# A change to a kernel

A Trainium2 kernel in Tile. Each change is traced through the code before it is run; then its result is given, and at the end why.

## The inputs

From the reference program:

~~~python
kernel_name = 'mk_conv_preact_d4_conv_nhwc16_321fe6'
~~~

The reference program's inputs, by name, type and shape:

~~~text
x: float32 [1024, 16, 16, 16]
L0_conv_core0: float32 [1, 16, 16, 16]
L0_conv_core1: float32 [16, 16, 16, 16]
L0_conv_core2: float32 [16, 16, 16, 1]
L1_conv_conv1_w: float32 [16, 1, 3, 3]
L1_conv_conv1_b: float32 [16]
L1_conv_conv2_w: float32 [16, 1, 3, 3]
L1_conv_conv2_b: float32 [16]
L1_conv_fc0_w: float32 [128, 48]
L1_conv_fc0_b: float32 [128]
L1_conv_fc1_w: float32 [16, 128]
L1_conv_fc1_b: float32 [16]
L2_conv_filters: float32 [3, 3, 16, 16]
L2_conv_bias: float32 [16]
L3_conv_conv1_w: float32 [16, 1, 3, 3]
L3_conv_conv1_b: float32 [16]
L3_conv_conv2_w: float32 [16, 1, 3, 3]
L3_conv_conv2_b: float32 [16]
L3_conv_fc0_w: float32 [128, 48]
L3_conv_fc0_b: float32 [128]
L3_conv_fc1_w: float32 [16, 128]
L3_conv_fc1_b: float32 [16]
~~~

## The kernel

This version passes the check below. Parts that the changes do not touch are left out, as marked.

~~~python
from collections import defaultdict
from contextlib import ExitStack
import concourse.bass as bass
import concourse.tile as tile
from concourse import mybir
from concourse._compat import with_exitstack
from concourse.masks import make_identity
F32 = mybir.dt.float32
BF16 = mybir.dt.bfloat16
AF = mybir.ActivationFunctionType
ALU = mybir.AluOpType
AX = mybir.AxisListType
ENG = mybir.EngineType
ORDERED = {ENG.PE, ENG.DVE, ENG.Activation, ENG.Pool, ENG.SP}
PSUM = bass.MemoryType.PSUM
B, S, C = 1024, 16, 16
P = 128
NB = 512
NCH = B // NB
NL = 32
HID = 128
GN_EPS = 1e-5
ALIVE = 0.1
TERMS = [
# ... lines 25 to 34 left out
XPATS = [(0, 1), (2, None), (None, 0), (1, 2)]
# ... lines 36 to 50 left out
TRIPLES = [
# ... lines 52 to 56 left out
NSLOT = 24
def triple(wo):
    k, w = divmod(3 * wo, S)
    if w >= S - 2:
        n = 2 if w == S - 1 else 3
        return n, 12 + 3 * n
    return w % 2, 6 * k + 3 * (w % 2)
def channel(q, k, g):
    return 12 * q + 3 * ((k - g) % 4) + k
@with_exitstack
def conv_preact_kernel(ctx: ExitStack, tc: tile.TileContext, a: dict, out: bass.AP):
    nc = tc.nc
    V, A, G, T = nc.vector, nc.scalar, nc.gpsimd, nc.tensor
    ctx.enter_context(tc.manual_schedule(engines=ORDERED))
    const = ctx.enter_context(tc.tile_pool(name="const", bufs=1))
    big = ctx.enter_context(tc.tile_pool(name="big", bufs=1))
    dram = ctx.enter_context(tc.tile_pool(name="dram", bufs=1, space=bass.MemoryType.DRAM))
    XN = [big.tile([P, NL, NB], F32, tag=f"xn{i}", name=f"xn{i}") for i in range(2)]
    xf = [
        [dram.tile([8, 4, P, NB], F32, tag=f"xf{l}_{n}", name=f"xf{l}_{n}") for n in range(NCH)]
        for l in range(5)
    ]
    xf[3] = xf[2]
    xr = [dram.tile([2, S, P, NB], F32, tag=f"xr{n}", name=f"xr{n}") for n in range(NCH)]
    pool = {}
    def stage(es, sb, ps):
        for key, sizes, kw in (("sb", sb, {}), ("ps", ps, {"space": PSUM})):
            p = es.enter_context(
                tc.tile_pool(name=f"{key}{len(pool)}", bufs=1, reuse_waits="tile", **kw)
            )
            pool[key] = p, sizes
        pool[len(pool)] = None
    def work(shape, tag, name, dt=F32):
        p, sizes = pool["sb"]
        return p.tile(shape, dt, tag=tag, name=name, bufs=sizes[tag])
    def bank(shape, tag, name):
        p, sizes = pool["ps"]
        return p.tile(shape, F32, tag=tag, name=name, bufs=sizes[tag])
    def psum(shape, name):
        return bank(shape, shared[0], name)
    flip, on_vector, shared = [0], [False], ["m"]
    def evac(dst, src):
        flip[0] ^= 1
        if flip[0] and not on_vector[0]:
            A.copy(dst, src)
        else:
            V.tensor_copy(dst, src)
    ident = const.tile([P, P], F32, tag="ident", name="ident")
    make_identity(nc, ident)
    def cst(name, shape, dt=F32):
        return const.tile(shape, dt, tag=name, name=name)
# ... lines 108 to 120 left out
        rows = slice(64 * hf, 64 * hf + 64)
# ... lines 122 to 155 left out
    def nca_weights(pre, room):
        L = {}
        fz = dram.tile([3, S + 2, HID], F32, tag=pre + "fz", name=pre + "fz")
        L["wy"] = wy = dram.tile([3, 4, 2, S, NSLOT, HID], F32, tag=pre + "wy", name=pre + "wy")
        L["pack"] = dram.tile([P, 833], F32, tag=pre + "pk", name=pre + "pk")
        flat = room.rearrange("p n b -> p (n b)")
        def tmp(rows, line, lo, n):
            return flat[0:rows, NB * line + lo : NB * line + lo + n]
        fc0n, fc1n = tmp(HID, 0, 0, 48), tmp(16, 0, 64, HID)
# ... lines 165 to 167 left out
        fs = tmp(96, 5, 0, S * HID)
# ... lines 169 to 205 left out
        def dense0():
            pt = psum([16, 3, HID], pre + "pt")
            for s in range(3):
                T.transpose(pt[:, s], fc0n[:, 16 * s : 16 * s + 16], ident)
            evac(fc0t, pt.rearrange("p s k -> p (s k)"))
            G.dma_start(
                fz[:, 1 : S + 1].rearrange("s h k -> h s k"), fc0t.rearrange("p (s k) -> p s k", s=3)
            )
            G.dma_start(fz[:, 0], zero[0:3])
            G.dma_start(fz[:, S + 1], zero[0:3])
        def bias_lines():
            pf = psum([48, 3 * HID], pre + "pf")
            T.matmul(pf, ones, fc0t, start=True, stop=True)
            V.tensor_scalar(fcb, pf, cb, None, ALU.mult)
        def bias_rows():
            pb = psum([HID, 256], pre + "pb")
            for s in range(3):
                T.matmul(
                    pb, fcb[:, HID * s : HID * s + HID], ind[:, s], start=s == 0, stop=s == 2
                )
            V.tensor_scalar(pk[:, 513:769], pb, b0, None, ALU.add)
        def dense1():
            pt = psum([P, 16], pre + "pt1")
            T.transpose(pt, fc1n, ident[0:16, 0:16])
            V.memset(pk[:, 769:833], 0.0)
            for par in range(2):
                evac(pk[:, 769 + 48 * par : 785 + 48 * par], pt)
        def xpats():
            xw = pk[:, 0:512].rearrange("p (n k) -> p n k", n=4)
            for n, pat in enumerate(XPATS):
                for v, s in enumerate(pat):
                    if s is not None:
                        G.dma_start(xw[16 * v : 16 * v + 16, n], fz[s, 1 : S + 1])
            for g in range(1, 4):
                G.dma_start(pk[32 * g : 32 * g + 32, 0:513], pk[0:32, 0:513])
            G.dma_start(L["pack"], pk)
        def taps():
            for n, terms in enumerate(TERMS):
                for s, kw in terms:
                    rows = slice(32 * s, 32 * s + 3)
                    V.tensor_copy(tk[rows, n], tc3[rows, :, kw])
            for s in range(3):
                for kh in range(3):
                    G.dma_start(
                        fs[32 * s + kh : 32 * s + kh + 1],
                        fz[s, 2 - kh : 18 - kh].rearrange("h k -> (h k)").unsqueeze(0),
                    )
# ... lines 253 to 272 left out
        def slots(n, i):
            return [6 * k + 3 * n + i for k in range(3)] if n < 2 else [12 + 3 * n + i]
        turn = [0]
        def fold(n):
            steps = []
            for f in range(2):
                uses = []
                for m, pats in enumerate(TRIPLES):
                    for i, pat in enumerate(pats):
                        over = m == 2 and i > 0 or m == 3 and i > 1
                        if over == bool(f):
                            for v in range(2):
                                if pat[v] == n:
                                    ks = range(3) if m < 2 else [m - 2]
                                    uses += zip(ks, slots(m, i), [v] * 3)
                if not uses:
                    continue
                e = fold_e[turn[0]]
                turn[0] ^= 1
                def half(a2, f=f, e=e):
                    pe = psum([P, NB], pre + "pe")
                    for hh in range(2):
                        h0 = NB * (2 * hh + a2)
                        T.matmul(
                            pe[64 * hh : 64 * hh + 36], tp[:, n, f], fs[:, h0 : h0 + NB],
                            start=True, stop=True,
                        )
                    for hh in range(2):
                        rows = slice(64 * hh, 64 * hh + 36)
                        evac(e[rows, NB * a2 : NB * a2 + NB], pe[rows])
                def send(e=e, uses=uses):
                    for k, s, v in uses:
                        for hh in range(2):
                            r0 = 64 * hh + 12 * k
                            G.dma_start(
                                wy.rearrange("q g v h s k -> v s (q g) h k")[
                                    v, s, :, 8 * hh : 8 * hh + 8
                                ],
                                e[r0 : r0 + 12].rearrange("p (h k) -> p h k", h=8),
                            )
                steps += [lambda half=half: half(0), lambda half=half: half(1), send]
            return steps
        steps = [inputs, dense0, bias_lines, bias_rows, dense1, taps, order, xpats]
        return L, steps + [x for n in range(len(TERMS)) for x in fold(n)]
    b2 = cst("b2", [P, 1])
    convw = cst("convw", [P, 448])
    def conv_weights():
        room = work([P, 2, NB], "t4", "convn").rearrange("p a b -> p (a b)")
        fn = room[:, 0:384].rearrange("p (y w o) -> p y w o", y=3, w=8)
        hn = room[:, 384:400]
        fw = convw[:, 0:384].rearrange("p (y w o v) -> p y w o v", y=3, w=4, v=2)
        hw = convw[:, 384:448].rearrange("p (e o v) -> p e o v", e=2, v=2)
        V.memset(room[:, 0:400], 0.0)
        V.memset(hw, 0.0)
        f = a["L2_conv_filters"]
        with nc.allow_non_contiguous_dma(reason="weights"):
            for w in range(8):
                for kw in range(3):
                    if 0 <= w + kw - 1 < 8:
                        wi = w + kw - 1
                        G.dma_start(
                            fn[32 * (wi // 2) + wi % 2 : 32 * (wi // 2) + 32 : 2, :, w],
                            f[:, kw].rearrange("y i o -> i y o"),
                        )
            for wh in range(2):
                for y in range(3):
                    r0 = 64 * wh + 16 * y
                    G.dma_start(hn[r0 : r0 + 16], f[y, 2 - 2 * wh])
            for m in range(4):
                for v in range(2):
                    G.dma_start(
                        b2[32 * m + v : 32 * m + 32 : 2], a["L2_conv_bias"].unsqueeze(1)
                    )
        def spread():
            for y in range(3):
                V.tensor_copy(fw[:, y], fn[:, y].rearrange("p (w v) o -> p w o v", v=2))
            for wh in range(2):
                rows = slice(64 * wh, 64 * wh + 64)
                for e in range(2):
                    V.tensor_copy(hw[rows, e, :, 1 - wh], hn[rows])
                V.memset(hw[64 * wh : 64 * wh + 16, 1], 0.0)
        return spread
    g_dram = dram.tile([2, 4, 2, 2 * S, S, P], F32, tag="g_dram", name="g_dram")
    c_dram = dram.tile([2, 16, 512], F32, tag="c_dram", name="c_dram")
    m_dram = dram.tile([16, P, 2, NB], F32, tag="m_dram", name="m_dram")
    PRODUCTS = [
        (4, (0, 0), {(1, 0): 1, (1, 1): -1}),
        (3, (1, 0), {(0, 0): 1, (1, 0): 1}),
        (5, (1, 1), {(0, 1): 1, (0, 0): -1}),
        (0, (0, 1), {(0, 1): 1, (1, 1): 1}),
        (6, 0, {(0, 0): 1, (1, 1): 1}),
        (2, 1, {(1, 1): 1}),
        (1, 2, {(0, 0): 1}),
    ]
    MIXED = [(4, 2, 3, 1), (5, 0, 1, 1), (6, 0, 3, 1), (2, 2, 0, -1), (1, 1, 3, -1)]
    def part_tile(p):
        flat = XN[p % 2].rearrange("p n b -> p (n b)")
        x = flat[:, 0:8192].rearrange("p (b t n i) -> p b t n i", b=2, t=4, n=2)
        e = flat[:, 8192:14336].rearrange("p (k t i) -> p k t i", k=3, t=4)
        return x, e
    mr = XN[0].rearrange("p n b -> p (n b)")[:, 14336:16384].rearrange("p (k n i) -> p k n i", k=2, n=2)
    def train_setup(room):
        c1t = room[0:16, 0:4096].rearrange("p (h i w a k) -> p h i w a k", h=2, i=S, w=4, a=2)
        ra = [room[0:16, 4096 + 512 * a2 : 4608 + 512 * a2].rearrange("p (s m b f) -> p s m b f", s=2, m=2, b=2) for a2 in range(2)]
        c0 = room[0:16, 5888:6144].rearrange("p (i o) -> p i o", o=S)
        c1n = work([P, 2, NB], "t4", "core1")[:, 0].rearrange("p (t f) -> p t f", t=2)
        r = work([P, NB], "n", "cores")
# ... lines 380 to 390 left out
        def cores():
            for h in range(2):
                for i2 in range(0, S, 4):
                    pt = bank([16, 4, P], "w", "pc1")
                    for j in range(4):
                        T.transpose(pt[:, j], c1n[:, h, 16 * (i2 + j) : 16 * (i2 + j) + 16], ident)
                    A.copy(c1t[:, h, i2 : i2 + 4].rearrange("p i w a k -> p i (w a k)"), pt)
            pt = bank([16, 2, P], "w", "pc0")
            for t in range(2):
                T.transpose(pt[:, t], c0n[:, t], ident)
# ... lines 401 to 405 left out
        def sums():
            c = c0.rearrange("p (b s t) o -> p s b (t o)", b=2, s=2)
            for a2 in range(2):
                G.memset(ra[a2], 0.0)
                G.tensor_copy(ra[a2][:, :, a2], c)
                G.dma_start(c_dram[a2], ra[a2].rearrange("p s m b f -> p (s m b f)"))
            st0["R"] = work([P, 2, 256], "R", "R")
            for g in range(4):
                G.dma_start(
                    st0["R"][32 * g : 32 * g + 32].rearrange("p s f -> p (s f)"),
                    c_dram.rearrange("a k f -> (a k) f"),
                )
        def gs(h, ih, o, ni, tag):
            if (h, ih, o) not in st0:
                if ih:
                    g = work([P, 2, NB], "t4", "g")
# ... lines 422 to 426 left out
            g, i2 = st0[h, ih, o]
            pg = bank([P, ni, 8, S], tag, "pg")
            for j in range(ni):
                T.matmul(
                    pg[:, j], c1t[:, h, 8 * ih + i2 + j].rearrange("p w a k -> p (w a k)"),
                    c2[:, P * o : P * o + P], start=True, stop=True,
                )
            A.copy(
                g[:, :, 16 * i2 : 16 * (i2 + ni)].rearrange("p o (j i) -> p j o i", j=ni), pg
            )
            st0[h, ih, o][1] += ni
            if i2 + ni == 8:
                nc.sync.dma_start(
                    g_dram[ih, 2 * h : 2 * h + 2, :, :, 8 * o : 8 * o + 8].rearrange(
                        "w v k o f -> (w v k) o f"
                    ),
                    g,
                )
        def all_gs(ih, tag):
            return [
                (1, lambda h=h, o=o: gs(h, ih, o, 4, tag)) for h in range(2) for o in range(2) for _ in range(2)
            ]
        return [cores, sums] + all_gs(0, "w"), all_gs(1, "m")
    def line_sum(parts, name, own, dear=False):
        st = {}
        def first():
            if own:
                st["t"] = parts[0]()
                return add(parts[1])()
            st["t"] = work([P, 2, NB], "t4", name)
            V.tensor_tensor(st["t"], parts[0](), parts[1](), ALU.add)
        def add(p):
            return lambda: V.tensor_tensor(st["t"], st["t"], p(), ALU.add)
        def last():
            st["s"] = work([P, NB], "s", name + "s")
            V.tensor_tensor(st["s"], st["t"][:, 0], st["t"][:, 1], ALU.add)
        x = 1.2 if dear else 0.0
        return st, [(1.2 + 2 * x, first)] + [(1.2 + x, add(p)) for p in parts[2:]] + [(0.8, last)]
    def squares(X, l0, n, on_act):
        def piece(l):
            def go():
                q = work([P, 2, NB], "t4", "sq")
                if on_act:
                    A.activation(q, X[:, l : l + 2], AF.Square)
                else:
                    V.tensor_tensor(q, X[:, l : l + 2], X[:, l : l + 2], ALU.mult)
                return q
            return go
        return [piece(l) for l in range(l0, l0 + n, 2)]
    def each(X, l0, n, m, op):
        def piece(l):
            def go():
                part = X[:, l : l + 2]
                V.tensor_tensor(part, part, m().unsqueeze(1).broadcast_to([P, 2, NB]), op)
            return (1.2, go)
        return [piece(l) for l in range(l0, l0 + n, 2)]
    def by_rows(steps):
        return [steps[8 * wh + h] for h in range(8) for wh in range(2)]
    def held(st, q=0):
        def copy():
            st["m", q] = work([P, NB], "s", "m")
            A.copy(st["m", q], st["p"])
        return (0, copy)
    def woven(steps, *more):
        out = []
        for i, step in enumerate(steps):
            out.append(step)
            out += [(0, x) if callable(x) else x for n, x in more if n == i + 1]
        return out
    def rstd(st, rows=slice(0, P)):
        def root():
            st["t"] = work([P, NB], "s", "t")
            A.activation(st["t"][rows], st["ve"][rows], AF.Sqrt)
        def newton():
            ve, t = st["ve"][rows], st["t"][rows]
            st["r"] = work([P, NB], "n", "r")
            r = st["r"][rows]
            V.reciprocal(r, t)
            V.tensor_tensor(t, r, r, ALU.mult)
            V.tensor_tensor(t, t, ve, ALU.mult)
            V.tensor_scalar(t, t, -0.5, 1.5, ALU.mult, ALU.add)
            V.tensor_tensor(r, r, t, ALU.mult)
        return [2, root, 3, (6, newton)]
    def norm_lines(X, on_act=True):
        parts = [lambda l=l: X[:, l : l + 2] for l in range(0, NL, 2)]
        s1, steps = line_sum(parts, "s1", False)
        s2, more = line_sum(squares(X, 0, NL, on_act), "s2", True, not on_act)
        st = {}
        def mean():
            st["p"] = psum([P, NB], "pmean")
            T.matmul(st["p"], gm_wc, s1["s"], start=True, stop=True)
        def var():
            st["v"] = psum([P, NB], "pvar")
            T.matmul(st["v"], gm_wc, s2["s"], start=True, stop=True)
        def keep():
            st["ve"] = work([P, NB], "n", "ve")
            V.tensor_scalar(st["ve"], st["v"], GN_EPS, None, ALU.add)
        steps = steps + [5, mean, 2, held(st), 2] + each(X, 0, NL, lambda: st["m", 0], ALU.subtract)
        steps += more + [5, var, 2, keep] + rstd(st)
        return steps + by_rows(each(X, 0, NL, lambda: st["r"], ALU.mult))
    def parts_cw(X, on_act):
        st = {}
        N = defaultdict(list)
        for q in range(4):
# ... lines 531 to 537 left out
            def mean_q(s1=s1):
                st["p"] = psum([P, NB], "pmean")
                T.matmul(st["p"], gm_cw, s1["s"], start=True, stop=True)
            def var_q(rows=rows, s2=s2):
                st["v"] = psum([P, NB], "pvar")
                T.matmul(
                    st["v"][rows], gv_cw.rearrange("p f j -> p (f j)"), s2["s"],
                    start=True, stop=True,
                )
            def keep_q(rows=rows):
                if "ve" not in st:
                    st["ve"] = work([P, NB], "n", "ve")
                V.tensor_scalar(st["ve"][rows], st["v"][rows], GN_EPS, None, ALU.add)
            def spread_q(rows=rows):
                st["p"] = psum([P, NB], "pr")
                T.matmul(st["p"], sel[rows], st["r"][rows], start=True, stop=True)
# ... lines 554 to 560 left out
    def alone(N, q):
        return (
            N["sums"][q] + [3, N["mean"][q], 1, N["held"][q], 1] + N["sq"][q]
            + [3, N["var"][q], 1, N["keep"][q]]
        )
    def norm_cw(X, on_act):
        st, N = parts_cw(X, on_act)
        sums, sq, hold = N["sums"], N["sq"], N["held"]
        mean, var, keep, spread = N["mean"], N["var"], N["keep"], N["spread"]
        steps = sums[0] + woven(sums[1], (2, mean[0]), (3, hold[0])) + [1] + sq[0]
        for q in (1, 2):
            steps += woven(
                sums[q + 1], (1, var[q - 1]), (3, keep[q - 1]), (3, mean[q]), (4, hold[q])
            ) + [2] + sq[q][:4]
            if q == 1:
                steps += sq[q][4:]
        steps += woven(sq[2][4:], (2, mean[3]), (3, hold[3]))
        steps += woven(sq[3], (2, var[2]), (4, keep[2])) + [5, var[3], 2, keep[3]]
        return steps + rstd(st) + [4] + scaled(N, range(4))
    def scaled(N, qs):
        steps = [N["spread"][qs[0]], 2, N["held"][qs[0]], 2]
        for q in qs:
            mul = N["mul"][q]
            if q < qs[-1]:
                mul = woven(mul, (2, N["spread"][q + 1]), (3, N["held"][q + 1]))
            steps += mul
        return steps
    def load_wc(X, src):
        return [
            lambda wh=wh, h=h: nc.sync.dma_start(X[:, 16 * wh + h : 16 * wh + h + 2], rows_wc(src, wh, h, 2))
            for wh in range(2)
            for h in range(0, S, 2)
        ]
    def load_cw(X, src):
        return [
            lambda q=q, w=w: nc.sync.dma_start(
                X[:, 8 * q + w : 8 * q + w + 2], src[w : w + 2, q].rearrange("w p b -> p w b")
            )
            for q in range(4)
            for w in range(0, 8, 2)
        ]
    def tile_cw(t, i):
        return t[i % 8, i // 8]
    def rows_wc(t, wh, h, n=1):
        t = t[4 * wh : 4 * wh + 4].rearrange("w q (c h) b -> (w q c) h b", h=S)
        return t[:, h : h + n]
    def rows_in(t, w):
        return t[w // 2].rearrange("q (c v h) b -> v (q c) h b", v=2, h=S)[w % 2]
    def input_steps(n, tag, lag, queue):
        st = {}
        slots = XN[1].rearrange("p n b -> p (n b)").rearrange("p (s f) -> p s f", s=8)
        X, E = part_tile(0)
        def load(half, bg):
            b0 = n * NB + bg * P
            queue.dma_start(
                slots[:, 4 * half + bg],
                a["x"][b0 : b0 + P, 8 * half : 8 * half + 8].rearrange("b h w c -> b (h w c)"),
            )
        def stats(half, bg):
            if half == 0 and bg == 0:
                st["b"] = work([P, NB], "s", "bn")[:, 0:384].rearrange(
                    "p (g k f e) -> p g k f e", g=4, k=8, f=2
                )
            x = slots[:, 4 * half + bg].rearrange("p (q g i) -> p q g i", g=8, i=2)
            for g in range(8):
                V.bn_stats(st["b"][:, bg, g, half], x[:, :, g])
# ... lines 627 to 646 left out
        def small():
            t = work([P, NB], "n", "small")
            st["mv"] = t[:, 0:64].rearrange("p (g k e) -> p g k e", g=4, k=8)
            st["ve"], st["t"], st["r"] = (
                t[:, 64 + 32 * j : 96 + 32 * j].rearrange("p (g k) -> p g k", g=4) for j in range(3)
            )
            for bg in range(4):
                for g in range(8):
                    V.bn_aggr(st["mv"][:, bg, g], st["b"][:, bg, g])
            V.tensor_scalar(st["ve"], st["mv"][:, :, :, 1], GN_EPS, None, ALU.add)
            A.activation(st["t"], st["ve"], AF.Sqrt)
        def newton():
            ve, t, r = st["ve"], st["t"], st["r"]
            V.reciprocal(r, t)
            V.tensor_tensor(t, r, r, ALU.mult)
            V.tensor_tensor(t, t, ve, ALU.mult)
            V.tensor_scalar(t, t, -0.5, 1.5, ALU.mult, ALU.add)
            V.tensor_tensor(r, r, t, ALU.mult)
        def widen(k):
            st["e", k] = e = work([P, NB], "s", "wide").rearrange("p (g f) -> p g f", g=4)
            src = st["mv"][:, :, :, 0] if k == 0 else st["r"]
            for bg in range(4):
                V.tensor_copy(
                    e[:, bg].rearrange("p (w g i) -> p w g i", w=8, i=2),
                    src[:, bg].unsqueeze(1).unsqueeze(3).broadcast_to([P, 8, 8, 2]),
                )
        def spread(k):
            pt = bank([P, 4, P], tag[0], "ptmr")
            for bg in range(4):
                T.transpose(pt[:, bg], st["e", k][:, bg], ident)
            A.copy(mr[:, k, n], pt.rearrange("p g b -> p (g b)"))
# ... lines 678 to 686 left out
    def normed(p, n, src=None):
        X, E = part_tile(p)
        def op(b, t, k):
            x = X[:, b, t : t + 2, n]
            y = x if k or src is None else X[:, b, t : t + 2, src]
            m = mr[:, k, n].unsqueeze(1).broadcast_to([P, 2, NB])
            V.tensor_tensor(x, y, m, ALU.mult if k else ALU.subtract)
        return [(1.2, lambda b=b, t=t, k=k: op(b, t, k)) for b in range(2) for t in (0, 2) for k in range(2)]
    def combined(p, first):
        X, E = part_tile(p)
        def op(t, k):
            h = slice(t, t + 2)
            x = {(b, n): X[:, b, h, n] for b in range(2) for n in range(2)}
            e = [E[:, j, h] for j in range(3)]
            out, y, z, f = [
                (x[1, 0], x[1, 0], x[0, 0], ALU.subtract),
                (e[0], x[0, 0], x[1, 1], ALU.add),
                (e[2], x[1, 0], e[0], ALU.add),
                (e[1], x[0, 0], x[0, 1], ALU.add),
                (x[0, 1], x[0, 1], x[1, 1], ALU.subtract),
            ][k]
            V.tensor_tensor(out, y, z, f)
# ... lines 709 to 711 left out
    def load_part(p):
        X, E = part_tile(p)
        return [
            lambda n=n, b=b: nc.sync.dma_start(
                X[:, b, :, n],
                xr[n][p // 2, 8 * b + 4 * (p % 2) : 8 * b + 4 * (p % 2) + 4].rearrange("h p b -> p h b"),
            )
            for n in range(2)
            for b in range(2)
        ]
    def part_steps(p):
        steps = load_part(p) + [10] + normed(p, 0) + normed(p, 1)
        return steps + combined(p, True) + combined(p, False)
    def output_steps(n):
        steps = []
        def load(h, st):
            st["x"] = work([P, 2, NB], "xs", "xs")
            st["o"] = work([P, 4, 2, P], "xo", "xo")
            for w in range(S):
                nc.sync.dma_start(
                    st["x"][16 * (w % 8) : 16 * (w % 8) + 16, w // 8], rows_in(xf[4][n], w)[:, h]
                )
        def turn(bg, st):
            pt = psum([P, 2, P], "ptout")
            for wh in range(2):
                T.transpose(pt[:, wh], st["x"][:, wh, bg * P : bg * P + P], ident)
            evac(st["o"][:, bg], pt)
        def store(h, st):
            nc.sync.dma_start(
                out[n * NB : n * NB + NB, h].rearrange("(g b) w c -> b g (w c)", g=4),
                st["o"].rearrange("p g w c -> p g (w c)"),
            )
# ... lines 744 to 753 left out
    def layer_train():
        st = st0
        phases = [(0, 0, 2), (0, 2, 7), (1, 0, 7), (2, 0, 7), (3, 0, 7)]
        units = [(ph, q, w) for ph in range(5) for q in range(4) for w in range(4)]
        def gload(u):
            if u >= len(units):
                return
            ph, q, w = units[u]
            st["g", u] = work([P, 2, P], "gq", "gq")
            for r in range(4):
                nc.sync.dma_start(
                    st["g", u][32 * r : 32 * r + 32],
                    g_dram[phases[ph][0] // 2, w, :, :, 4 * q + r].rearrange("v k f -> k v f"),
                )
# ... lines 768 to 786 left out
        def mix(u, i):
            if u >= len(units):
                return
            k, x, y, sign = MIXED[i]
            m0, m1 = phases[units[u][0]][1:]
            if k in [x[0] for x in PRODUCTS[m0:m1]]:
                w = st["w", u]
                V.tensor_tensor(w[:, k], w[:, x], w[:, y], ALU.add if sign > 0 else ALU.subtract)
        def tiles(t, q, w):
            return t[w : w + 5 : 4, q].rearrange("w p b -> p w b")
        def place(u, n):
            ph, q, w = units[u]
            if ph == 4 and n == 0:
                return XN[0][:, 8 * q + w : 8 * q + w + 5 : 4]
            return st["r", u][:, :, n]
        def fetch(u):
            if u >= len(units):
                return
            ph, q, w = units[u]
            st["r", u] = work([P, 2, 2, NB], "r", "r0")
            if ph == 1:
                for (a2, n), j in (((1, 1), 0), ((0, 0), 1)):
                    nc.sync.dma_start(st["r", u][:, a2, n], m_dram[4 * q + w, :, j])
            for n in range(2) if ph > 1 else ():
                nc.sync.dma_start(place(u, n), tiles(xf[1][n], q, w))
        def residual(u):
            ph, q, w = units[u]
            x = st["x"] = work([P, 2, NB], "t4", "res0")
            for c in range(4):
                for v in range(2):
                    r0 = 32 * c + 16 * v
                    l0 = 16 * (2 * w + v) + 4 * q + c
                    nc.sync.dma_start(
                        x[r0 : r0 + 16], xr[ph - 2][:, :, l0].rearrange("a h b -> h a b")
                    )
        def store(u):
            ph, q, w = units[u]
            if ph == 0:
                nc.sync.dma_start(m_dram[4 * q + w], st["r", u][:, 0])
                return
            for n in range(2):
                nc.sync.dma_start(tiles(xf[1][n], q, w), place(u, n))
        def pieces(u, k):
# ... lines 830 to 834 left out
            def go(t0):
                X, E = part_tile(p)
                if t0 == 0:
                    st["po"] = bank([P, NB], "o", "po0")
                po, at = st["po"], 2 * k + t0 // 2
                for t in range(t0, t0 + 2):
                    x = E[:, what, t] if isinstance(what, int) else X[:, what[0], t, what[1]]
                    T.matmul(po, st["w", u][:, matrix, t], x, start=t == 0, stop=t == 3)
                if at == 0:
                    build(u + 1)
                if at == 1 and u > 0:
                    store(u - 1)
                if at == mid:
                    gload(u + 2)
                for i in range(5):
                    if at == min(5 + i, 2 * mid - 1):
                        mix(u + 1, i)
                if at == (late or mid):
                    fetch(u + 1)
                if at == 3 and ph in (2, 3):
                    residual(u)
                if t0 == 2:
                    gather(u, k, po, goes)
                if u == len(units) - 1 and at == 2 * mid - 1:
                    store(u)
            return [lambda: go(0), lambda: go(2)]
        def gather(u, k, po, goes):
            ph = units[u][0]
            if ph == 0:
                A.copy(st["r", u][:, 0, k], po)
                return
            r = {(a2, n): place(u, n)[:, a2] for a2 in range(2) for n in range(2)}
            if ph == 1 and k == 0:
                V.tensor_tensor(r[1, 0], r[1, 1], r[0, 0], ALU.add)
            for at, sign in goes.items():
                if ph == 1 and at == (0, 1) and k == 0:
                    A.copy(r[at], po)
                elif ph == 1 and at == (1, 1) and k == 1:
                    V.tensor_tensor(r[at], po, r[at], ALU.subtract)
                else:
                    V.tensor_tensor(r[at], r[at], po, ALU.add if sign > 0 else ALU.subtract)
            if k == 4 and ph in (2, 3):
                V.tensor_tensor(place(u, ph - 2), place(u, ph - 2), st["x"], ALU.add)
        def start():
            gload(0)
            gload(1)
            build(0)
            for i in range(5):
                mix(0, i)
            fetch(0)
        steps = []
        for i in range(5):
            p, m0, m1 = phases[i]
            steps.append([x for u in range(16 * i, 16 * i + 16) for k in range(m1 - m0) for x in pieces(u, k)])
        return start, steps
    conv = dict(
        fw=convw[:, 0:384].rearrange("p (y m) -> p y m", y=3),
        hw=convw[:, 384:448].rearrange("p (e m) -> p e m", e=2),
    )
    def layer_conv(X, n):
        st = {}
        def start():
            halo(0, A)
        def halo(k, queue=nc.sync):
            t = st["h", k] = work([P, 4, NB], "hx", "hx")
            for wh in range(2):
                src = X[slice(97, 128, 2) if wh else slice(0, 32, 2), 16 * (1 - wh) : 16 * (1 - wh) + 16]
                for y in range(3):
                    r0, h0 = 64 * wh + 16 * y, 4 * k + y - 1
                    lo, hi = max(h0, 0), min(h0 + 4, S)
                    queue.dma_start(t[r0 : r0 + 16, lo - h0 : hi - h0], src[:, lo:hi])
                    if lo > h0:
                        queue.dma_start(t[r0 : r0 + 16, 0:1], src[:, 0:1])
        def inner(h, y):
            for wh in range(2):
                T.matmul(
                    st["po", h][wh], conv["fw"][:, y], X[:, 16 * wh + h + y - 1],
                    start=y == max(0, 1 - h), stop=y == min(2, S - h),
                )
        def across(h):
            rows = 32 if h == S - 1 else 48
            for wh in range(2):
                cols = slice(0, 32) if wh else slice(96, 128)
                T.matmul(
                    st["po", h][wh][cols], conv["hw"][64 * wh : 64 * wh + rows, h == 0],
                    st["h", h // 4][64 * wh : 64 * wh + rows, h % 4], start=False, stop=False,
                )
        def first(h):
            if h % 2 == 0 and h > 0:
                finish(h - 1)
            if h % 4 == 1 and h + 4 < S:
                halo(h // 4 + 1)
            st["po", h] = [bank([P, NB], "o", "po2") for _ in range(2)]
            inner(h, max(0, 1 - h))
        def last(h):
            inner(h, min(2, S - h))
            if h % 2 == 0 or h == S - 1:
                finish(h)
        waiting = []
        def finish(h):
            for wh in range(2):
                r = work([P, NB], "r", "conv")
                A.activation(r, st["po", h][wh], AF.Identity, bias=b2)
                waiting.append((rows_wc(xf[2][n], wh, h), r.unsqueeze(1)))
            while waiting and 2 * h + 2 - len(waiting) < 4 * (h - 4):
                G.dma_start(*waiting.pop(0), accum_op=ALU.add)
        steps = []
        for h in range(0, S, 2):
            for j in (h, h + 1):
                steps.append(lambda j=j: first(j))
                if 0 < j < S - 1:
                    steps.append(lambda j=j: inner(j, 1))
            steps += [
                lambda h=h: (across(h), across(h + 1)), lambda h=h: last(h), lambda h=h: last(h + 1)
            ]
        return start, steps
    def layer_nca(X, n, l, L, xo=None):
        st = {}
        quads = [(q, w2, v) for q in range(4) for w2 in range(8) for v in range(2)]
        AHEAD, FAR = 2, 3
        BANKS, SKEW = 6, (0, 1, 2, 1)
        def rows_of(q, w2, v):
            return [16 * (4 * q + j) + 2 * w2 + v for j in range(4)]
        def weights(m):
            if m >= len(quads):
                return
            q, w2, v = quads[m]
            slot = triple(2 * w2 + v)[1]
            if q > 0:
                st["wq", m] = work([P, 3, HID], "wq", "wq")
                nc.sync.dma_start(
                    st["wq", m],
                    L["wy"][q - 1].rearrange("g v h s k -> (g v h) s k")[:, slot : slot + 3],
                )
        def lines(m):
            if m >= len(quads) or triple(2 * quads[m][1] + quads[m][2])[0] < 2:
                return
            nx = st["nx", m] = work([P, 2, NB], "nx", "nx")
            for r in rows_of(*quads[m]):
                tiles = row_tiles(r)
                g = tiles[0][0] % 4
                over = [t[0] % C for t in tiles if t[0] % 4 != g]
                c, n1 = over[0], len(over)
                nc.sync.dma_start(
                    nx[32 * g : 32 * g + 32, 0:n1],
                    X[32 * (c % 4) : 32 * (c % 4) + 32, 8 * (c // 4) : 8 * (c // 4) + n1],
                )
        def fetch(i):
            r = st["r", *divmod(i, 8)] = work([P, NB], "r", "res1")
            nc.sync.dma_start(r, tile_cw(xf[l][n], i))
        def start():
            st["m"] = work([P, 8, NB], "mask", "mask", BF16)
            for m in range(AHEAD):
                weights(m)
            for m in range(FAR):
                lines(m)
        def fc1(q, w2, v, hid):
            if v == 0:
                st["po"] = bank([P, NB], "o", "po1")
                if q > 0:
                    fetch(8 * q + w2)
            po = st["po"]
            for j in range(4):
                T.matmul(
                    po[32 * j : 32 * j + 32], nca["w1"][:, v], hid[j], start=v == 0, stop=v == 1
                )
            if v == 1:
                finish(q, w2, po)
        def finish(q, w2, po):
            if q == 0:
                V.tensor_scalar(
                    st["f", w2][64:96], po[96:128], nca["b1"][96:128], ALIVE, ALU.add, ALU.is_gt
                )
            u = st["u", q, w2] = work([P, NB], "u", "u")
            V.scalar_tensor_tensor(u, po, nca["b1"], X[:, 8 * q + w2], ALU.add, ALU.add)
            if q > 0:
                residual(q, w2)
                return
            ws = range(w2 - 1 if w2 else 0, 8 if w2 == 7 else w2)
            def masked():
                for w in ws:
                    mask(w)
                    residual(0, w)
            for w in ws:
                fetch(w)
            after(3, masked)
        def flags(w2):
            f = st["f", w2] = work([P, NB], "f", "flags", BF16)
            V.tensor_scalar(f[96:128], X[96:128, w2], ALIVE, None, ALU.is_gt)
# ... lines 1024 to 1037 left out
        def residual(q, w2):
            u, r = st["u", q, w2], st["r", q, w2]
            G.tensor_tensor(u, u, st["m"][:, w2], ALU.mult)
            G.tensor_tensor(r, r, u, ALU.add)
            if xo is None:
                after(7, lambda: nc.sync.dma_start(tile_cw(xf[l + 1][n], 8 * q + w2), r))
            else:
                after(8, lambda: turn(q, w2, r))
        def turn(q, w2, r):
            pt = psum([P, 4, 4, 2, S], "ptx")
            for bg in range(4):
                T.transpose(
                    pt[:, bg].rearrange("p c v h -> p (c v h)"), r[:, bg * P : bg * P + P], ident
                )
            for v in range(2):
                evac(
                    xo[:, :, :, 2 * w2 + v, 4 * q : 4 * q + 4].rearrange("p g h c -> p g c h"),
                    pt[:, :, :, v],
                )
        later = []
        def after(n, fn):
            later.append((st["slot"] + n, fn))
        def plan():
# ... lines 1061 to 1066 left out
            while f < len(quads):
# ... lines 1068 to 1086 left out
                t, begun = t + 1, begun + 1
        def step(slot):
            def go():
                t = st["slot"]
                if isinstance(slot, int):
                    q, w2, v = quads[slot]
                    fc1(q, w2, v, [st["hid", slot, j] for j in range(4)])
                else:
                    for x in slot:
                        tile_of_row(*x)
                due = [fn for n, fn in later if n <= t]
                later[:] = [x for x in later if x[0] > t]
                for fn in due:
                    fn()
                st["slot"] = t + 1
            return go
# ... lines 1103 to 1127 left out
        def rest():
            while later:
                step([])()
        st["slot"] = 0
        return start, [step(slot) for slot in plan()] + [rest]
    def run(layer, us, loads, *spans, by=0.0):
        start, main = layer
        start()
        loads, done = list(loads), 0
        todo = []
        for bg, lo, hi in spans:
            bg = [b if isinstance(b, tuple) else (1, b) if callable(b) else (b, None) for b in bg]
            idle = sum(b[0] for b in bg if b[1] is None) / (us * (hi - lo))
            less = min(1.0, 0.7 / idle) if idle else 1.0
            weight = sum(b[0] for b in bg if b[1] is not None)
            at = lo
            for cost, step in bg:
                if step is None:
                    at += cost * less / us
                else:
                    todo.append((at, step))
                    at += (hi - lo) * (1 - idle * less) * cost / weight
        todo.sort(key=lambda x: x[0])
        for i, step in enumerate(main):
            step()
            part = (i + 1) / len(main)
            while done < len(loads) and done < len(loads) * part / (by or 1e-9):
                loads[done]()
                done += 1
            while todo and (todo[0][0] < part or i == len(main) - 1):
                todo.pop(0)[1]()
    def put(L):
        return lambda: nc.sync.dma_start(pack, L["pack"])
    X0, X1 = XN
    gn = dict(t4=3, s=3, n=2)
    def steps_of(*more):
        return (lambda: None), [x for m in more for x in m]
    def now(steps):
        for step in steps:
            step = step[1] if isinstance(step, tuple) else step
            if callable(step):
                step()
    def beside(xs, ys):
        pause = [12, 8, 1, 1, 6, 6, 4, 4] + [1] * (len(xs) - 8)
        return [z for x, y, t in zip(xs, ys, pause) for z in (x, 2.6, y, 2.6, t)]
    L1, make1 = nca_weights("L1_conv_", X1[:, 0:16])
    L3, make3 = nca_weights("L3_conv_", X1[:, 16:32])
    with ExitStack() as es:
# ... lines 1176 to 1186 left out
        start()
        now(normed(0, 0, 1) + combined(0, True))
        tag[0] = "m"
        late = lines[0][10:] + lines[1][4:]
        loads, stat, lines, tail = input_steps(1, tag, 2, G)
        woven_in = [x for j in range(2) for i in range(4) for x in stat[j][i : i + 1] + lines[j][4 * i : 4 * i + 4]]
        run(
            steps_of(phases[0]), 130, (),
            (late[:6] + loads[0:4] + late[6:] + loads[4:] + later + woven_in + tail + normed(0, 1) + combined(0, False), 0.0, 1.0),
        )
        run(
            steps_of(phases[1]), 350, (),
            (beside(make1, make3), 0.0, 0.74), (part_steps(1), 0.75, 0.98),
        )
        for i in (2, 3):
            run(
                steps_of(phases[i]), 415, (), (part_steps(i), 0.05, 0.9),
                ([lambda: conv.update(s=conv_weights()), 60, lambda: conv["s"]()] if i == 2 else [0.0], 0.0, 0.5),
            )
        nst, N = parts_cw(X0, True)
        for q in range(4):
            bg = alone(N, q - 1) if q else [0.0]
            if q == 3:
                bg = bg + rstd(nst, slice(0, 96)) + [3] + scaled(N, range(3))
            run(
                steps_of(phases[4][56 * q : 56 * q + 56]), 104, [put(L1)] if q == 3 else (),
                (bg, 0.08, 0.95),
            )
    nst.clear()
    last = alone(N, 3) + rstd(nst, slice(96, 128)) + [3] + scaled(N, [3])
    nca_sb = dict(t4=2, s=3, n=2, wq=5, mask=1, f=5, hid=8, u=2, r=4, nx=1)
    nca_ps = dict(h=6, o=2)
    conv_sb, conv_ps = dict(gn, s=3, r=12, hx=3), dict(o=6, m=2)
    on_vector[0] = True
    with ExitStack() as es:
        shared[0] = "o"
        stage(es, nca_sb, nca_ps)
        run(
            layer_nca(X0, 0, 1, L1), 250, load_cw(X1, xf[1][1]), (last, 0.0, 0.18),
            (norm_cw(X1, False), 0.21, 1.0), by=0.3,
        )
        run(
            layer_nca(X1, 1, 1, L1), 245, load_wc(X0, xf[2][0]), (norm_lines(X0, False), 0.2, 1.0), by=0.3
        )
    with ExitStack() as es:
        shared[0] = "m"
        stage(es, conv_sb, conv_ps)
        run(layer_conv(X0, 0), 108, load_wc(X1, xf[2][1]), (norm_lines(X1), 0.09, 1.08), by=0.07)
        run(
            layer_conv(X1, 1), 108, load_cw(X0, xf[3][0]) + [put(L3)], (norm_cw(X0, True), 0.09, 1.1), by=0.07
        )
    with ExitStack() as es:
        shared[0] = "o"
        stage(es, nca_sb, nca_ps)
        run(layer_nca(X0, 0, 3, L3), 245, load_cw(X1, xf[3][1]), (norm_cw(X1, False), 0.2, 1.0), by=0.3)
    with ExitStack() as es:
        stage(es, dict(nca_sb, xs=2, xo=2), nca_ps)
        xo = X0.rearrange("p n b -> p (n b)").rearrange("p (g h w c) -> p g h w c", g=4, h=S, w=S)
        run(layer_nca(X1, 1, 3, L3, xo), 280, (), (output_steps(0), 0.0, 1.0))
        for h in range(0, S, 8):
            for g in range(4):
                b0 = NB + g * P
                nc.sync.dma_start(
                    out[b0 : b0 + P, h : h + 8].rearrange("b h w c -> b (h w c)"),
                    xo[:, g, h : h + 8].rearrange("p h w c -> p (h w c)"),
                )
_INS = ["x", "L0_conv_core0", "L0_conv_core1", "L0_conv_core2"]
for _l in ("L1_conv_", "L3_conv_"):
    _INS += [_l + n for n in ("conv1_w", "conv1_b", "conv2_w", "conv2_b", "fc0_w", "fc0_b", "fc1_w", "fc1_b")]
_INS += ["L2_conv_filters", "L2_conv_bias"]
def kernel(**inputs):
    import numpy as _np
    import concourse.bacc as _bacc
    from concourse.bass_utils import run_bass_kernel_spmd as _run
    nc = _bacc.Bacc("TRN2", target_bir_lowering=False, num_devices=1)
    arrays, args = {}, {}
    for name in _INS:
        v = _np.ascontiguousarray(inputs[name])
        arrays[f"in_{name}_dram"] = v
        args[name] = nc.dram_tensor(
            f"in_{name}_dram", v.shape, mybir.dt.from_np(v.dtype), kind="ExternalInput"
        ).ap()
    out = nc.dram_tensor("out_0_dram", (B, S, S, C), F32, kind="ExternalOutput").ap()
# ... lines 1270 to 1274 left out
~~~

## The check

Each version is built for the chip and then run in the instruction-level simulator with its race detector on. The run must end, and the outputs must be finite and agree with the reference within bounds. A version can fail by a data race, a semaphore race, a deadlock, NaN or inf, wrong values, a read of memory that it has not written, or a refusal by the build. The simulator fills memory that was never written with NaN and refuses most reads of bytes that still belong to an earlier tile. Tile gives a tile its slot at its first write; tiles of one tag take their slots in the order in which the code first writes them, while other ready work may be reordered; a deadlock over slots is found when the kernel is built. The race detector takes semaphore waits and drains, with what follows from them, as order. Queue order serves between TensorE's matmuls and transposes, except in the row-tile case below; on another engine it does not order a compute instruction's write after an earlier compute instruction's read, whatever the distance. It also counts as data races, when nothing orders them, two engines on one PSUM bank and 32-partition quadrant, reads included; two matmuls from different row tiles of one tiling mode into one bank and quadrant; and two Pool instructions in which different Q7 cores both read or both write the same 16 partitions, the cores being counted from each operand's start partition. A wait on an engine's compute instruction covers its earlier compute instructions. Most reads of SBUF or PSUM bytes last written under another tensor's name are refused, padding included.

## Change 1, to the kernel above

~~~diff
--- before.py
+++ after.py
@@ -315,14 +315,14 @@
         steps = [inputs, dense0, bias_lines, bias_rows, dense1, taps, order, xpats]
         return L, steps + [x for n in range(len(TERMS)) for x in fold(n)]
     b2 = cst("b2", [P, 1])
-    convw = cst("convw", [P, 448])
+    convw = cst("convw", [P, 512])
     def conv_weights():
         room = work([P, 2, NB], "t4", "convn").rearrange("p a b -> p (a b)")
         fn = room[:, 0:384].rearrange("p (y w o) -> p y w o", y=3, w=8)
-        hn = room[:, 384:400]
+        hn = room[:, 384:448].rearrange("p (n e o) -> p n e o", n=2, e=2)
         fw = convw[:, 0:384].rearrange("p (y w o v) -> p y w o v", y=3, w=4, v=2)
-        hw = convw[:, 384:448].rearrange("p (e o v) -> p e o v", e=2, v=2)
-        V.memset(room[:, 0:400], 0.0)
+        hw = convw[:, 384:512].rearrange("p (n e o v) -> p n e o v", n=2, e=2, v=2)
+        V.memset(room[:, 0:448], 0.0)
         V.memset(hw, 0.0)
         f = a["L2_conv_filters"]
         with nc.allow_non_contiguous_dma(reason="weights"):
@@ -336,8 +336,9 @@
                         )
             for wh in range(2):
                 for y in range(3):
-                    r0 = 64 * wh + 16 * y
-                    G.dma_start(hn[r0 : r0 + 16], f[y, 2 - 2 * wh])
+                    for e in range(2):
+                        r0 = 32 * (y + e)
+                        G.dma_start(hn[r0 + wh : r0 + 32 : 2, wh, e], f[y, 2 - 2 * wh])
             for m in range(4):
                 for v in range(2):
                     G.dma_start(
@@ -347,10 +348,7 @@
             for y in range(3):
                 V.tensor_copy(fw[:, y], fn[:, y].rearrange("p (w v) o -> p w o v", v=2))
             for wh in range(2):
-                rows = slice(64 * wh, 64 * wh + 64)
-                for e in range(2):
-                    V.tensor_copy(hw[rows, e, :, 1 - wh], hn[rows])
-                V.memset(hw[64 * wh : 64 * wh + 16, 1], 0.0)
+                V.tensor_copy(hw[:, wh, :, :, 1 - wh], hn[:, wh])
         return spread
     g_dram = dram.tile([2, 4, 2, 2 * S, S, P], F32, tag="g_dram", name="g_dram")
     c_dram = dram.tile([2, 16, 512], F32, tag="c_dram", name="c_dram")
@@ -451,17 +449,24 @@
         st = {}
         def first():
             if own:
-                st["t"] = parts[0]()
-                return add(parts[1])()
+                st["t"], st["q"] = parts[0](), parts[1]()
+                return add(1)()
             st["t"] = work([P, 2, NB], "t4", name)
             V.tensor_tensor(st["t"], parts[0](), parts[1](), ALU.add)
-        def add(p):
-            return lambda: V.tensor_tensor(st["t"], st["t"], p(), ALU.add)
+        def add(i):
+            def go():
+                x = st["q"] if own else parts[i]()
+                if own and not dear and i + 1 < len(parts):
+                    st["q"] = parts[i + 1]()
+                V.tensor_tensor(st["t"], st["t"], x, ALU.add)
+                if own and dear and i + 1 < len(parts):
+                    st["q"] = parts[i + 1]()
+            return go
         def last():
             st["s"] = work([P, NB], "s", name + "s")
             V.tensor_tensor(st["s"], st["t"][:, 0], st["t"][:, 1], ALU.add)
         x = 1.2 if dear else 0.0
-        return st, [(1.2 + 2 * x, first)] + [(1.2 + x, add(p)) for p in parts[2:]] + [(0.8, last)]
+        return st, [(1.2 + 2 * x, first)] + [(1.2 + x, add(i)) for i in range(2, len(parts))] + [(0.8, last)]
     def squares(X, l0, n, on_act):
         def piece(l):
             def go():
@@ -889,22 +894,31 @@
         return start, steps
     conv = dict(
         fw=convw[:, 0:384].rearrange("p (y m) -> p y m", y=3),
-        hw=convw[:, 384:448].rearrange("p (e m) -> p e m", e=2),
+        hw=convw[:, 384:512].rearrange("p (n e m) -> p n e m", n=2, e=2),
     )
     def layer_conv(X, n):
         st = {}
+        pending = []
         def start():
-            halo(0, A)
-        def halo(k, queue=nc.sync):
-            t = st["h", k] = work([P, 4, NB], "hx", "hx")
-            for wh in range(2):
-                src = X[slice(97, 128, 2) if wh else slice(0, 32, 2), 16 * (1 - wh) : 16 * (1 - wh) + 16]
-                for y in range(3):
-                    r0, h0 = 64 * wh + 16 * y, 4 * k + y - 1
-                    lo, hi = max(h0, 0), min(h0 + 4, S)
-                    queue.dma_start(t[r0 : r0 + 16, lo - h0 : hi - h0], src[:, lo:hi])
-                    if lo > h0:
-                        queue.dma_start(t[r0 : r0 + 16, 0:1], src[:, 0:1])
+            for copy in halo(0):
+                copy()
+        def halo(k):
+            steps = []
+            def begin():
+                st["h", k] = work([P, 2, 2, NB], "hx", "hx")
+                if k == 0:
+                    G.memset(st["h", k][0:32, :, 0], 0.0)
+            def copy(b, wh):
+                ls = [l for l in (4 * k - 1 + b, 4 * k + 1 + b) if 0 <= l < S]
+                at = (ls[0] - (4 * k - 1 + b)) // 2
+                l0 = 16 * (1 - wh) + ls[0]
+                A.copy(
+                    st["h", k][32 * b : 32 * b + 32, wh, at : at + len(ls)],
+                    X[96 * wh : 96 * wh + 32, l0 : l0 + 2 * len(ls) - 1 : 2],
+                )
+            def piece(b, wh):
+                return lambda: ((b, wh) == (0, 0) and begin(), copy(b, wh))
+            return [piece(b, wh) for b in range(4) for wh in range(2)]
         def inner(h, y):
             for wh in range(2):
                 T.matmul(
@@ -912,24 +926,36 @@
                     start=y == max(0, 1 - h), stop=y == min(2, S - h),
                 )
         def across(h):
-            rows = 32 if h == S - 1 else 48
+            rows = slice(0, 96 if h >= S - 2 else P)
             for wh in range(2):
                 cols = slice(0, 32) if wh else slice(96, 128)
                 T.matmul(
-                    st["po", h][wh][cols], conv["hw"][64 * wh : 64 * wh + rows, h == 0],
-                    st["h", h // 4][64 * wh : 64 * wh + rows, h % 4], start=False, stop=False,
+                    st["po", h][wh][cols], conv["hw"][rows, wh, h % 2],
+                    st["h", h // 4][rows, wh, h // 2 % 2], start=False, stop=False,
                 )
         def first(h):
+            if h % 4 == 0 and h + 4 < S:
+                pending.extend(halo(h // 4 + 1))
+            st["po", h] = [bank([P, NB], "o", "po2") for _ in range(2)]
+            inner(h, max(0, 1 - h))
+            if h % 2 == 0 and h > 0:
+                finish(h - 2)
+        def middle(h):
+            inner(h, 1)
             if h % 2 == 0 and h > 0:
                 finish(h - 1)
-            if h % 4 == 1 and h + 4 < S:
-                halo(h // 4 + 1)
-            st["po", h] = [bank([P, NB], "o", "po2") for _ in range(2)]
-            inner(h, max(0, 1 - h))
         def last(h):
             inner(h, min(2, S - h))
-            if h % 2 == 0 or h == S - 1:
+            if h == S - 1:
+                finish(h - 1)
                 finish(h)
+        def step(*fs):
+            def go():
+                for f in fs:
+                    f()
+                if pending:
+                    pending.pop(0)()
+            return go
         waiting = []
         def finish(h):
             for wh in range(2):
@@ -941,11 +967,12 @@
         steps = []
         for h in range(0, S, 2):
             for j in (h, h + 1):
-                steps.append(lambda j=j: first(j))
+                steps.append(step(lambda j=j: first(j)))
                 if 0 < j < S - 1:
-                    steps.append(lambda j=j: inner(j, 1))
+                    steps.append(step(lambda j=j: middle(j)))
             steps += [
-                lambda h=h: (across(h), across(h + 1)), lambda h=h: last(h), lambda h=h: last(h + 1)
+                step(lambda h=h: across(h), lambda h=h: across(h + 1)),
+                step(lambda h=h: last(h)), step(lambda h=h: last(h + 1)),
             ]
         return start, steps
     def layer_nca(X, n, l, L, xo=None):
@@ -1231,9 +1258,9 @@
     with ExitStack() as es:
         shared[0] = "m"
         stage(es, conv_sb, conv_ps)
-        run(layer_conv(X0, 0), 108, load_wc(X1, xf[2][1]), (norm_lines(X1), 0.09, 1.08), by=0.07)
+        run(layer_conv(X0, 0), 108, load_wc(X1, xf[2][1]), (norm_lines(X1), 0.09, 1.04), by=0.07)
         run(
-            layer_conv(X1, 1), 108, load_cw(X0, xf[3][0]) + [put(L3)], (norm_cw(X0, True), 0.09, 1.1), by=0.07
+            layer_conv(X1, 1), 108, load_cw(X0, xf[3][0]) + [put(L3)], (norm_cw(X0, True), 0.09, 1.06), by=0.07
         )
     with ExitStack() as es:
         shared[0] = "o"
~~~

### Trace

1. The diff, in order.
 - `convw` widens from 448 to 512 columns.
 - `conv_weights`: `hn` becomes (n=2, e=2, o=16) over `room` 384:448. `hw` becomes (n, e, o, v) over 384:512. New row blocks are `32 * (y + e)`, and one copy per `wh` replaces the copies and a memset.
 - `line_sum`: `add` takes an index, and the next square is made ahead and kept in `st["q"]` (tag `t4`).
 - `conv["hw"]` gets a new view.
 - `layer_conv`: `halo` turns from DMAs into a `G.memset` and `A.copy` pieces (tag `hx`, [P,2,2,NB]). `across` uses 128 or 96 rows. `finish` moves to `first`, `middle` and the last `last`. `step` pops `pending`.
 - `run` spans end at 1.04 and 1.06.

2. Weights. For y=0..2 and e=0..1, `r0` runs over 0, 32, 64 and 32, 64, 96. `hn[r0 + wh : r0 + 32 : 2, wh, e]` is 16 partitions by 16, matching `f[y, 2 - 2 * wh]`. The largest, r0=96 with wh=1, covers 97..127. Unwritten entries are zero from `V.memset(room[:, 0:448], 0.0)`. `hw[:, wh, :, :, 1 - wh]` and `hn[:, wh]` are both (p, e, o), and `V.memset(hw, 0.0)` fills the other v columns. 2*2*32 = 128 columns matches 384:512. `convw` grows by 256 bytes per partition, and `hx` stays 8 KiB per slot.

3. Do halo rows meet the right weights? Block b, index `at`, holds line 4k-1+b+2at. Output h = 4k+2at+e with tap y needs line h+y-1, that is b = e+y, exactly the weight block `32 * (y + e)`. The parity is kept: the old source took even partitions from 0 for wh=0 and odd ones from 97 for wh=1; now all 32 are copied, and weights stand only at offset `wh` with step 2. Values on the other parity meet zero weights.

4. Is any unwritten byte read?
 - k=0, b=0: lines -1 and 1 leave [1], so at=(1+1)//2=1; index 0 is covered by `G.memset(st["h", k][0:32, :, 0], 0.0)` for both wh.
 - k=1: lines 3+b and 5+b are both in range for all b, so every byte is written.
 - k=3, b=3: lines 14 and 16 leave [14] at index 0. Rows 96:128, index 1, stay unwritten, but only h=14 and 15 read index 1 there, and `96 if h >= S - 2` excludes those rows. At h=15 the missing tap is line 16, rightly absent.
 
 The h=0 special case removed from `hw` is carried by the zeroed block. A read of unwritten bytes is ruled out here.

5. Are pieces emitted before `across` needs them? `start` emits halo(0) whole. `first(0)` extends `pending` by 8. The pair h=0 has 6 steps and h=2 has 7, so 13 steps, each of which can pop one piece, precede `first(4)`, while the first `across` using k=1 belongs to pair 4. Later groups have 14 steps for 8 pieces. The last extension is at h=8. `begin` runs with the first piece, so `st["h", k]` exists for the rest.
 
 For slots, `hx=3`: k=3 begins at `first(8)` and takes k=0's slot, last read by `across(3)`. The second layer's halo(0) takes k=1's slot, read last by `across(7)` of the earlier layer. No slot waits on a later reader.

6. Copy legality. `A.copy` moves 32 partitions from start 0 or 96 to start 32b, SBUF to SBUF, with shapes [32, len, 512] on both sides; `l0 + 2 * len(ls) - 1 : 2` yields len lines. The starts are quadrant aligned. The kernel already shifts quadrants in `st["f", w2][64:96], po[96:128]`. The new memset starts at partition 0, so Pool cores keep their own partitions. Cross-engine dependencies are tracked by Tile: memset and copies precede the matmul reads, and X reads precede the later loads into X.

7. PSUM banks: `o=6`, two per h. At `first(2)`, h=0 and 1 hold four and h=2 takes the last two; `finish(0)` follows. `middle(2)` emits `finish(1)`. `first(3)` takes h=0's banks, already evacuated in code order. At `first(4)` the banks are those of h=1, evacuated in `middle(2)`. Middle trip: `first(9)` needs h=6, which `first(8)` finished. At the end `finish(12)` is in `first(14)`, `finish(13)` in `middle(14)`, and 14 and 15 in `last(15)`. Each h finishes once, ascending, after its own `last`.

 The `r` count also holds: at h=5 twelve are unsent before any dispatch, equal to `r=12`, then four are sent; at h=15 the threshold 44 exceeds 32 and all go out.

8. `across` keeps start=False after an opening `inner` over the whole bank, so it accumulates, as the Trainium skill's PSUM page describes for matmuls without `first_mm` where bits are set. Its stationary operand is [128 or 96, 32] with output quadrant 0 or 96. Both of its input operands start at partition 0, so row tiles at 64 disappear and no row tile pair of `across` shares a bank from different starts.

9. `line_sum` with `dear` (NCA, `t4=2`): squares 0 and 1 are live, V adds 1, then square 2 takes square 1's slot. Each later add consumes `st["q"]` before the next square; the final index makes none. Step counts are unchanged, so `sq[q][:4]` still cuts at the same place; what parts_cw puts in it is in lines left out.

10. The not-dear path with t4=3: square 2 is written before the add of square 1, three slots in use; square 3 takes square 1's slot, whose add was emitted one step earlier. That is clean.

 But `last = alone(N, 3)` comes from `parts_cw(X0, True)` and is run inside the stage with `t4=2`. If its squares are on ACT, does it lock? `st["t"]` holds slot 0 and square 1 slot 1. Square 2, on ACT, must wait for V's add of square 1. That add depends on squares 0 and 1 only, both earlier on ACT, and V's queue holds nothing between that needs square 2. Square 3 likewise waits on the add of square 2. First writes keep tag order, and V's ready add may proceed while ACT waits, so there is a stall without a cycle. The train stage's own `t4` is in lines left out.

11. ACT order in the conv stage: halo copies wait for X and for old `across` matmuls; `finish` waits for emitted matmuls; squares wait for earlier adds. PE waits on earlier ACT work. All waits point backward in code order. `run` flushes `todo` at the last step, so 1.04 and 1.06 lose nothing.

12. Weighing: indices, banks and slots all close. The riskiest new access is the prefetch at `t4=2`, closed by the add reading only `st["t"]` and square 1; next is the `hx` tail, closed by `96 if h >= S - 2`. The residual doubt is the builder's handling of that slot wait, which would be a deadlock. The forecast is a pass.

Verdict before the run: it passes the check (chance of passing: 81 in 100).

### Result

The version passed the check. It also gave the right result on a Trainium2 chip.

## Why change 1 passed

A near version read memory that it had not written, or went out of bounds:

~~~text
RuntimeError: Attempt to read data for sbuf tensor hx_12595 (id: 1231) accessed memory that's potentially conflicting with
  - hx_12396 (line 91, id: 1211)
~~~

From that version to this one:

~~~diff
--- before.py
+++ after.py
@@ -927,5 +927,5 @@
                 )
         def across(h):
-            rows = slice(0, 96 if h == S - 1 else P)
+            rows = slice(0, 96 if h >= S - 2 else P)
             for wh in range(2):
                 cols = slice(0, 32) if wh else slice(96, 128)
~~~

The place most easily broken is the tail of the last halo tile. `copy` fills only the lines in range. For k=3, b=3 the candidates are lines 14 and 16, so `ls` is [14], `at` is 0, and rows 96:128 at index 1 are never written. `across` picks its index by `h // 2 % 2`, so in that tile h=14 and h=15 both read index 1. The line `rows = slice(0, 96 if h >= S - 2 else P)` keeps both off those rows.

The near version excluded only h=15, so h=14 read all 128 rows. Its message names the tile read, `hx_12595`, and an earlier one, `hx_12396`. With `hx=3` these are likely k=3 and the k=0 tile whose slot it took; the message does not give k. At h=14 the weights of block 3 are zero, since y + e is at most 2 for e=0, but the read itself is refused. That rule comes from the check and the message: most reads of bytes that still belong to an earlier tile are refused, and this one was. Dropping the rows loses nothing: h=14 has zero weights there, and at h=15 block 3 would be line 16, outside the image.

At the other end, line -1 is covered by `G.memset(st["h", k][0:32, :, 0], 0.0)`. The near version on a chip: not run.

The trace in hindsight. Step 4 decided it: it found the unwritten rows 96:128 at index 1, both outputs that read them, and the bound that excludes them. Step 12 ranked the `t4=2` prefetch above the `hx` tail; the near run shows the tail was a real edge. Steps 9 and 10 rested partly on `parts_cw`, whose deciding lines are left out. Step 10 argued a stall without a cycle, and step 12 kept a doubt about the builder's handling of that slot wait; the pass settles that this program builds and its simulator run ends, and the separate chip result was right.

To carry over. When a halo buffer packs several lines into row blocks and the copy clips lines at the image edge, list every output that reads the clipped block, those with zero weights there included, and check that the read's row range leaves it out or that the block was zeroed in this tile, as the `G.memset` does for line -1.
